# A change to a kernel

A Trainium2 kernel in raw Bass for eight cores. Each change is traced through the code before it is run; then its result is given, and at the end why.

## The inputs

From the reference program:

~~~python
kernel_name = 'mk_dlrm_tower_d1_rec_r8_aa4b4a'
~~~

The reference program's inputs, by name, type and shape, before any split over the cores:

~~~text
dense_ctx: float32 [1024, 16]
ids: int32 [1024, 32]
tbl_0: float32 [12500, 32]
tbl_1: float32 [1000, 32]
tbl_2: float32 [125000, 32]
tbl_3: float32 [1250, 32]
tbl_4: float32 [125000, 32]
tbl_5: float32 [1250, 32]
tbl_6: float32 [1000, 32]
tbl_7: float32 [1250, 32]
tbl_8: float32 [1000, 32]
tbl_9: float32 [125000, 32]
tbl_10: float32 [125000, 32]
tbl_11: float32 [125000, 32]
tbl_12: float32 [1000, 32]
tbl_13: float32 [12500, 32]
tbl_14: float32 [1250, 32]
tbl_15: float32 [12500, 32]
tbl_16: float32 [125000, 32]
tbl_17: float32 [12500, 32]
tbl_18: float32 [12500, 32]
tbl_19: float32 [12500, 32]
tbl_20: float32 [12500, 32]
tbl_21: float32 [1000, 32]
tbl_22: float32 [12500, 32]
tbl_23: float32 [1000, 32]
tbl_24: float32 [12500, 32]
tbl_25: float32 [1250, 32]
tbl_26: float32 [12500, 32]
tbl_27: float32 [1000, 32]
tbl_28: float32 [1250, 32]
tbl_29: float32 [1250, 32]
tbl_30: float32 [1250, 32]
tbl_31: float32 [1250, 32]
W_top1: float32 [272, 512]
b_top1: float32 [512]
W_top2: float32 [512, 256]
b_top2: float32 [256]
W_top3: float32 [256, 1]
L0_rec_filter_0: float32 [1, 1024, 128]
L0_rec_filter_1: float32 [1, 4096, 128]
~~~

## The kernel

This version passes the check below.

~~~python
from contextlib import ExitStack
import numpy as np
import concourse.bass as bass
from concourse import mybir
P = 128
F32 = mybir.dt.float32
F32R = mybir.dt.float32r
I32 = mybir.dt.int32
U32 = mybir.dt.uint32
ALU = mybir.AluOpType
ACT = mybir.ActivationFunctionType
AX = mybir.AxisListType.X
CORES = 8
BATCH = 1024
FIELDS = 32
DIM = 32
UNITS = 128
DENSE = 16
HID1, HID2 = 512, 256
ROWS = BATCH // CORES
GATHER_ROWS = P // FIELDS
GATHERS = ROWS // GATHER_ROWS
SLABS = 8
SLAB_ROWS = ROWS // SLABS
SLAB_GATHERS = SLAB_ROWS // GATHER_ROWS
COLS = SLAB_ROWS * DIM
TILES = COLS // P
TILE_DIM = DIM // TILES
SHIFTS = P // FIELDS
EARLY = 2
FULL = FIELDS // 2 // SHIFTS
LAST = FULL
LAST_FIELDS = FIELDS // 2
CHUNKS = FULL + 1
PAIR_COLS = FULL * P + LAST_FIELDS
BLOCKS = 3
BLOCK_K = BLOCKS * FIELDS
TWO = 2
FOLDS = FULL + TWO
GROUP = 4
TILE_STEPS = FIELDS // GROUP
STEPS = TILES * TILE_STEPS
MIX_BANKS = 6
ROLES = ["ADADADAD", "ADADAADA"] * 2
FIRST_ROLES = ["ADADADAD"] * 3 + ["ADADAADA"]
LAST_ROLES = ["ADADADAD", "ADADADAD", "ADADADDD", "ADADADAD"]
LAST_ADDS = 1
PROD_TILES = 4
MAX_A = max(r.count("A") for r in FIRST_ROLES + ROLES + LAST_ROLES)
EARLY_GATHERS = 5 * SLAB_GATHERS
ALL_TILES = SLABS * TILES
LAST_TILE = ALL_TILES - 1
def roles(tile):
    of_slab = FIRST_ROLES if tile < TILES else ROLES if tile < ALL_TILES - TILES else LAST_ROLES
    return of_slab[tile % TILES]
def a_steps(tile):
    return [k for k, r in enumerate(roles(tile)) if r == "A"]
def d_steps(tile):
    return [k for k, r in enumerate(roles(tile)) if r == "D"]
def prods_before(tile):
    return sum(len(a_steps(i)) for i in range(tile))
def macs_before(tile):
    return sum(len(d_steps(i)) for i in range(tile)) * GROUP
def sums_before(tile):
    return sum(len(a_steps(i)) - 1 for i in range(tile))
LEAD = {
    "x0": [29],
    "pairs": [50, 46, 42, 38, 34], "last high": [31], "last low": [29],
    "layer 1": [26, 23, 20, 17, 15], "finish": [12], "low": [11], "sum": [-7],
}
EARLY_LEAD = {
    1: LEAD | {"x0": [32], "multiply": [32, 31, 30, 29, 28], "copy": [30, 28, 26, 24, 22],
               "transpose": [28, 26, 24, 22, 20], "layer 1": [17, 16, 15, 14, 13], "finish": [9], "low": [8],
               "sum": [-17], "pairs": [], "last high": [], "last low": []},
}
LATER_LEAD = LEAD | {"multiply": [], "copy": [], "transpose": []}
FIRST_SUM_AT = 9
SUM2_AT, FIRST_SUM2_AT = 26, 10
ADD_AT, ADD_LAG = 3, 3
WARM_UP = 36
HALVES = 2
HALF_COLS = COLS // HALVES
HALF_TILES = TILES // HALVES
HALF_ROWS = SLAB_ROWS // HALVES
HALF_GATHERS = SLAB_GATHERS // HALVES
HALF_DIM = DIM // HALF_TILES
GROUPS = HALVES + SLABS - 1
VECTOR_COPIES = [1, 3]
W1_HIGH = [3, 5, 6]
W1_LOW = [2, 4, 5]
W0_LAST_AT = 3
W0_HIGH_AT, W0_LOW_AT = 8, 17
MLP_EARLY = [2, 1, 1]
W1_FIRST, W1_EARLY = 1, 4
def offsets_of_tables(rows):
    first = np.cumsum([0] + rows[:-1])
    return np.tile(first, GATHER_ROWS).astype(np.int32)[:, None]
def fold_rows():
    a, b = np.full((2, P, FOLDS), -1)
    for t in range(FOLDS):
        if t < FULL:
            m, s = np.divmod(np.arange(P), SHIFTS)
            other = (m + s + SHIFTS * t) % FIELDS
            used = np.full(P, True)
        else:
            block, which, m = np.unravel_index(np.arange(P), (P // FIELDS, TWO, LAST_FIELDS))
            other = m + LAST_FIELDS
            used = (block < BLOCKS) & (which == t - FULL)
        a[used, t] = (other * FIELDS + m)[used]
        mirrored = used & (other != m)
        b[mirrored, t] = (m * FIELDS + other)[mirrored]
    return a, b
def block_ones():
    column = np.arange(P)[:, None]
    return np.concatenate([column // TILE_DIM == np.arange(SLAB_ROWS), column // HALF_DIM == np.arange(HALF_ROWS)],
                          axis=1).astype(np.float32)
def column_rows():
    order = np.arange(ROWS).reshape(SLABS, SLAB_GATHERS, GATHER_ROWS)
    first = order[0].reshape(HALVES, HALF_GATHERS, GATHER_ROWS).transpose(0, 2, 1)
    return np.concatenate([first.reshape(-1), order[1:].transpose(0, 2, 1).reshape(-1)])
def group_of(tile):
    return tile // HALF_TILES if tile < TILES else HALVES - 1 + tile // TILES
def copied_by(n, half, t):
    if n > 0:
        return "scalar", HALVES * (CHUNKS - len(VECTOR_COPIES)) + (n - 1) * CHUNKS + t + 1
    mine = [c for c in range(CHUNKS) if (c in VECTOR_COPIES) == (t in VECTOR_COPIES)]
    return "vector" if t in VECTOR_COPIES else "scalar", half * len(mine) + mine.index(t) + 1
def turned_before(n):
    return 0 if n <= 0 else (HALVES + n - 1) * CHUNKS
def wait(engine, semaphore, count):
    if count > 0:
        engine.wait_ge(semaphore, count)
def due(step, work):
    for n in range(1, SLABS):
        for part, lead in enumerate(EARLY_LEAD.get(n, LATER_LEAD)[work]):
            if n * STEPS - lead == step and (work != "pairs" or part < chunks(n)):
                if not work.startswith("last") or has_last(n):
                    yield n, part
def has_last(n):
    return n >= EARLY and (n - EARLY) % TWO == 0
def chunks(n):
    return CHUNKS if has_last(n) else FULL
def pairs_before(n):
    return sum(chunks(m) for m in range(EARLY, n))
def lasts_before(n):
    return sum(has_last(m) for m in range(EARLY, n))
def cur1_before(n):
    return 0 if n <= 0 else HALVES + n - 1
def bank_taken(step):
    tile, k = divmod(step, TILE_STEPS)
    if k in a_steps(tile):
        return "A", prods_before(tile) + a_steps(tile).index(k) + 1
    return "D", macs_before(tile) + (d_steps(tile).index(k) + 1) * GROUP
def build_program(nc, dense_t, ids_t, table, fold_a_in, fold_b_in, w1_in, ones_in,
                  top1_in, top1_d_in, bias1_in, top2_in, bias2_in, top3_in, out):
    ctx = ExitStack()
    with ctx:
        def sb(name, shape, dt=F32):
            return ctx.enter_context(nc.sbuf_tensor(name, shape, dt))
        def ps(name):
            return ctx.enter_context(nc.psum_tensor(name, [P, 512], F32))
        def sem(name):
            return ctx.enter_context(nc.semaphore(name))
        ids_sb = sb("ids_sb", [P, GATHERS + 1], I32)
        idx = sb("idx", [P, GATHERS], I32)
        land = sb("land", [P, GATHERS, DIM])
        x0 = sb("x0", [P, SLABS - EARLY, TILES, FIELDS])
        x0_twice = sb("x0_twice", [P, EARLY, TILES, 2 * FIELDS])
        turning = sb("turning", [P, TILES, PAIR_COLS])
        ident = sb("ident", [P, P])
        base = sb("base", [P, 2, COLS])
        window = sb("window", [P, 2, FULL, COLS])
        base_last = sb("base_last", [BLOCK_K, 2, COLS])
        window_last = sb("window_last", [BLOCK_K, 2, COLS])
        pairs = sb("pairs", [P, 2, CHUNKS, COLS])
        pairs_last = sb("pairs_last", [BLOCK_K, COLS], F32R)
        fold_a = sb("fold_a", [P, FOLDS, UNITS])
        fold_b = sb("fold_b", [P, FOLDS, UNITS])
        tail_a = sb("tail_a", [LAST_FIELDS, UNITS])
        tail_b = sb("tail_b", [LAST_FIELDS, UNITS])
        w0 = sb("w0", [P, FOLDS, UNITS])
        w0_tail = sb("w0_tail", [LAST_FIELDS, UNITS])
        w0_last = sb("w0_last", [BLOCK_K, TWO, UNITS], F32R)
        cur1 = sb("cur1", [P, COLS])
        cur1_hi = sb("cur1_hi", [P, 2, COLS], F32R)
        cur1_lo = sb("cur1_lo", [P, 2, COLS], F32R)
        w1_hi = sb("w1_hi", [P, FIELDS * UNITS], F32R)
        w1_lo = sb("w1_lo", [P, FIELDS * UNITS], F32R)
        prod = sb("prod", [P, PROD_TILES, MAX_A, GROUP * UNITS])
        w1_raw = prod[:, 2:4, :, :].rearrange("p t a c -> p (t a c)")
        part = sb("part", [P, 2, GROUP * UNITS])
        folded = sb("folded", [P, 2 * UNITS])
        cur2 = sb("cur2", [P, 2, UNITS])
        acc2 = sb("acc2", [P, 2, UNITS])
        ones = sb("ones", [P, SLAB_ROWS + HALF_ROWS])
        sum1 = sb("sum1", [P, ROWS])
        sum2 = sb("sum2", [P, ROWS])
        dense = sb("dense", [DENSE, ROWS])
        top1 = sb("top1", [P, 2, HID1])
        top1_d = sb("top1_d", [DENSE, HID1])
        top2 = sb("top2", [P, HID1 // P, HID2])
        top3 = sb("top3", [P, HID2 // P])
        bias1 = sb("bias1", [P, HID1 // P])
        bias2 = sb("bias2", [P, HID2 // P])
        h1 = sb("h1", [P, HID1 // P, ROWS])
        h2 = sb("h2", [P, HID2 // P, ROWS])
        y_sb = sb("y_sb", [1, ROWS])
        mix = [ps(f"mix{i}") for i in range(MIX_BANKS)]
        layer1_ps = ps("layer1_ps")
        sums_ps = ps("sums_ps")
        acc2_ps = sums_ps[:, ROWS:ROWS + UNITS]
        scratch = nc.dram_tensor("fields_scratch", (SLABS, 2 * FIELDS, COLS), F32, kind="Internal").ap()
        ids_loaded = sem("ids_loaded")
        idx_ready = sem("idx_ready")
        gathered_half = [sem(f"gathered_half{i}") for i in range(HALVES)]
        gathered = [None] + [sem(f"gathered{n}") for n in range(1, SLABS)]
        scratch_written = [sem(f"scratch_written{n}") for n in range(SLABS)]
        window_loaded = [sem(f"window_loaded{n}") for n in range(SLABS)]
        last_loaded = [sem(f"last_loaded{n}") for n in range(SLABS)]
        w1_loaded = [sem(f"w1_loaded{k}") for k in range(TILE_STEPS)]
        fold_loaded = sem("fold_loaded")
        last_fold_loaded = sem("last_fold_loaded")
        ones_loaded = sem("ones_loaded")
        mlp_loaded = sem("mlp_loaded")
        ident_steps = sem("ident_steps")
        w0_ready = sem("w0_ready")
        w0_high = sem("w0_high")
        w0_low = sem("w0_low")
        w1_high = sem("w1_high")
        w1_low = sem("w1_low")
        x0_twice_ready = sem("x0_twice_ready")
        x0_ready = sem("x0_ready")
        multiplied = sem("multiplied")
        transposed = sem("transposed")
        copied_scalar = sem("copied_scalar")
        copied_vector = sem("copied_vector")
        pairs_ready = sem("pairs_ready")
        last_high = sem("last_high")
        last_low = sem("last_low")
        layer1_done = sem("layer1_done")
        cur1_ready = sem("cur1_ready")
        lo_ready = sem("lo_ready")
        sum1_ready = sem("sum1_ready")
        mix_done = sem("mix_done")
        prods_done = sem("prods_done")
        macs_done = sem("macs_done")
        sums_done = sem("sums_done")
        folds_done = sem("folds_done")
        last_folded = sem("last_folded")
        last_summed = sem("last_summed")
        acc2_added = sem("acc2_added")
        sum2_done = sem("sum2_done")
        sum2_ready = sem("sum2_ready")
        mlp_done = sem("mlp_done")
        h1_scalar = sem("h1_scalar")
        h1_vector = sem("h1_vector")
        h2_scalar = sem("h2_scalar")
        h2_vector = sem("h2_vector")
        y_ready = sem("y_ready")
        stored = sem("stored")
        block = ctx.enter_context(nc.Block())
        STEP_COLS = GROUP * UNITS
        row, slab = COLS, 2 * FIELDS * COLS
        N_MLP = 7
        def by_tile(ap):
            return ap.rearrange("p (j b d) -> p b j d", b=SLAB_ROWS, d=TILE_DIM)
        def by_row(ap):
            return ap.rearrange("p (b j d) -> p b j d", j=TILES, d=TILE_DIM)
        def mlp_bank(c):
            return mix[(SLABS * STEPS + c) % MIX_BANKS]
        def half_cols(half):
            return slice(half * HALF_COLS, (half + 1) * HALF_COLS)
        def half_by_tile(ap):
            return ap.rearrange("p (j b d) -> p b j d", b=HALF_ROWS, d=HALF_DIM)
        def half_by_row(ap):
            return ap.rearrange("p (b j d) -> p b j d", b=HALF_ROWS, d=HALF_DIM)
        def half_bank(half):
            return (layer1_ps if half == 0 else sums_ps)[:, 0:HALF_COLS]
        def landing(half, t):
            return mix[(half * CHUNKS + t) % MIX_BANKS][:, 0:HALF_COLS]
        def tiles_of(n, half):
            return slice(half * HALF_TILES, (half + 1) * HALF_TILES) if n == 0 else slice(0, TILES)
        def scale_of(n, j, h):
            return x0_twice[:, n, j, h:h + 1] if n < EARLY else x0[:, n - EARLY, j, h:h + 1]
        def x0_pairs(n, half, t):
            tiles = tiles_of(n, half)
            count = tiles.stop - tiles.start
            first = (n * TILES + tiles.start) * 2 * FIELDS
            row_of = [EARLY * TILES * 2 * FIELDS, P]
            by_tiles = [2 * FIELDS, count]
            if t < FULL:
                one = bass.AP(x0_twice, first, [row_of, by_tiles, [1, FIELDS], [0, SHIFTS]])
                other = bass.AP(x0_twice, first + SHIFTS * t, [row_of, by_tiles, [1, FIELDS], [1, SHIFTS]])
                to = turning[:, tiles, t * P:(t + 1) * P].rearrange("p j (m s) -> p j m s", s=SHIFTS)
            else:
                one = bass.AP(x0_twice, first, [row_of, by_tiles, [1, LAST_FIELDS]])
                other = bass.AP(x0_twice, first + LAST_FIELDS, [row_of, by_tiles, [1, LAST_FIELDS]])
                to = turning[:, tiles, FULL * P:]
            return to, one, other
        @block.sync
        def _(sp):
            sp.dma_start(ids_sb[:], ids_t).then_inc(ids_loaded, 16)
            sp.dma_start(fold_a[:, 0:FULL, :], fold_a_in[:, 0:FULL, :]).then_inc(fold_loaded, 16)
            sp.dma_start(tail_a[:], fold_a_in[0:LAST_FIELDS, FULL, :]).then_inc(fold_loaded, 16)
            def read_w1(k):
                cols = slice(k * STEP_COLS, (k + 1) * STEP_COLS)
                sp.dma_start(w1_raw[:, cols], w1_in[k, :, :]).then_inc(w1_loaded[k], 16)
            def write_fields(n):
                sp.wait_ge(gathered[n], 16 * SLAB_GATHERS)
                for copy in range(2):
                    rows = scratch[n, copy * FIELDS:(copy + 1) * FIELDS, :]
                    sp.dma_start(rows.rearrange("f (r g d) -> r f g d", r=GATHER_ROWS, d=DIM),
                                 land[:, n * SLAB_GATHERS:(n + 1) * SLAB_GATHERS, :]
                                 ).then_inc(scratch_written[n], 16)
            def fields(n, first, *dims):
                return bass.AP(scratch.tensor, n * slab + first * row, [*dims, [1, COLS]])
            def read_windows(n):
                sp.wait_ge(scratch_written[n], 16 * 2)
                wait(sp, pairs_ready, pairs_before(n - 1))
                sp.dma_start(base[:, n % 2, :],
                             fields(n, 0, [row, FIELDS], [0, SHIFTS])).then_inc(window_loaded[n], 16)
                for t in range(FULL):
                    sp.dma_start(window[:, n % 2, t, :],
                                 fields(n, SHIFTS * t, [row, FIELDS], [row, SHIFTS])).then_inc(window_loaded[n], 16)
            def read_last(n):
                two = [0 if n + 1 == SLABS else slab, TWO]
                if n + 1 < SLABS:
                    sp.wait_ge(scratch_written[n + 1], 16 * 2)
                for to, first in ((base_last, 0), (window_last, LAST_FIELDS)):
                    for block in range(BLOCKS):
                        sp.dma_start(to[block * FIELDS:(block + 1) * FIELDS, n // TWO % 2, :],
                                     fields(n, first, two, [row, LAST_FIELDS])).then_inc(last_loaded[n], 16)
            for k in range(W1_FIRST, W1_EARLY):
                read_w1(k)
            sp.wait_ge(gathered_half[0], 16 * HALF_GATHERS)
            for k in range(W1_EARLY, TILE_STEPS):
                read_w1(k)
            sp.dma_start(fold_a[:, FULL:, :], fold_a_in[:, FULL:, :]).then_inc(last_fold_loaded, 16)
            sp.dma_start(fold_b[:, FULL:, :], fold_b_in[:, FULL:, :]).then_inc(last_fold_loaded, 16)
            sp.dma_start(ones[:], ones_in).then_inc(ones_loaded, 16)
            for n in range(EARLY, SLABS):
                if has_last(n):
                    write_fields(n)
                read_windows(n)
                if has_last(n):
                    if n + 1 < SLABS:
                        write_fields(n + 1)
                    read_last(n)
                if n == EARLY:
                    sp.dma_start(dense[:], dense_t).then_inc(mlp_loaded, 16)
                    sp.dma_start(top1[:], top1_in).then_inc(mlp_loaded, 16)
                    sp.dma_start(top1_d[:], top1_d_in).then_inc(mlp_loaded, 16)
                    sp.dma_start(top2[:], top2_in).then_inc(mlp_loaded, 16)
                    sp.dma_start(top3[:], top3_in).then_inc(mlp_loaded, 16)
                    sp.dma_start(bias1[:], bias1_in).then_inc(mlp_loaded, 16)
                    sp.dma_start(bias2[:], bias2_in).then_inc(mlp_loaded, 16)
            sp.wait_ge(y_ready, 1)
            sp.dma_start(out, y_sb[:]).then_inc(stored, 16)
            sp.wait_ge(stored, 16)
        @block.gpsimd
        def _(pool):
            def gather(g):
                nc.gpsimd.indirect_dma_start(
                    out=land[:, g, :], out_offset=None, in_=table,
                    in_offset=bass.IndirectOffsetOnAxis(ap=idx[:, g:g + 1].bitcast(U32), axis=0),
                ).then_inc(gathered_half[g // HALF_GATHERS] if g < SLAB_GATHERS else gathered[g // SLAB_GATHERS], 16)
            def add_product(tile, i):
                products = len(a_steps(tile))
                mine = [prod[:, tile % PROD_TILES, a, :] for a in range(products)]
                total = part[:, tile % 2, :]
                if i == 0:
                    wait(pool, folds_done, 2 * (tile - 2) + 1)
                else:
                    pool.wait_ge(sums_done, sums_before(tile) + i)
                if i + 2 < products:
                    pool.wait_ge(prods_done, prods_before(tile) + i + 3)
                    nc.gpsimd.tensor_tensor(total, mine[1] if i == 0 else total, mine[i + 2],
                                            ALU.add).then_inc(sums_done, 1)
                else:
                    pool.wait_ge(macs_done, macs_before(tile + 1))
                    nc.gpsimd.tensor_tensor(total, total, mine[0], ALU.add).then_inc(sums_done, 1)
            def fold(tile, i):
                if i == 0:
                    wait(pool, folds_done, 2 * tile)
                    pool.wait_ge(sums_done, sums_before(tile + 1))
                    nc.gpsimd.tensor_tensor(folded[:], part[:, tile % 2, 0:2 * UNITS], part[:, tile % 2, 2 * UNITS:],
                                            ALU.add).then_inc(folds_done, 1)
                else:
                    pool.wait_ge(folds_done, 2 * tile + 1)
                    wait(pool, acc2_added, tile - 1)
                    nc.gpsimd.tensor_tensor(cur2[:, tile % 2, :], folded[:, 0:UNITS], folded[:, UNITS:],
                                            ALU.add).then_inc(folds_done, 1)
            def add_up(tile):
                additions = len(a_steps(tile)) - 1
                for i in range(additions):
                    add_product(tile, i)
                    if tile > 0 and i < 2:
                        fold(tile - 1, i)
            def add_up_last():
                for i in range(2):
                    fold(LAST_TILE - 1, i)
                for i in range(LAST_ADDS):
                    add_product(LAST_TILE, i)
            nc.gpsimd.memset(ident[:], 0.0).then_inc(ident_steps, 1)
            pool.wait_ge(ident_steps, 1)
            nc.gpsimd.affine_select(out=ident[:], in_=ident[:], compare_op=ALU.not_equal, fill=1.0,
                                    base=0, pattern=[[-1, P]], channel_multiplier=1).then_inc(ident_steps, 1)
            pool.wait_ge(ids_loaded, 16)
            nc.gpsimd.tensor_tensor(idx[:], ids_sb[:, 0:GATHERS],
                                    ids_sb[:, GATHERS:GATHERS + 1].to_broadcast([P, GATHERS]),
                                    ALU.add).then_inc(idx_ready, 1)
            pool.wait_ge(idx_ready, 1)
            for g in range(EARLY_GATHERS):
                gather(g)
            for tile in range(LAST_TILE):
                add_up(tile)
                if EARLY_GATHERS + tile < GATHERS:
                    gather(EARLY_GATHERS + tile)
            add_up_last()
        @block.scalar
        def _(act):
            act.dma_start(fold_b[:, 0:FULL, :], fold_b_in[:, 0:FULL, :]).then_inc(fold_loaded, 16)
            act.dma_start(tail_b[:], fold_b_in[0:LAST_FIELDS, FULL, :]).then_inc(fold_loaded, 16)
            for k in range(W1_FIRST):
                cols = slice(k * STEP_COLS, (k + 1) * STEP_COLS)
                act.dma_start(w1_raw[:, cols], w1_in[k, :, :]).then_inc(w1_loaded[k], 16)
            def round_w1(k):
                cols = slice(k * STEP_COLS, (k + 1) * STEP_COLS)
                act.wait_ge(w1_loaded[k], 16)
                nc.scalar.activation(w1_hi[:, cols], w1_raw[:, cols], ACT.Copy).then_inc(w1_high, 1)
            def round_w0():
                act.wait_ge(w0_ready, 3)
                nc.scalar.activation(w0_last[:], w0[0:BLOCK_K, FULL:, :], ACT.Copy).then_inc(w0_high, 1)
            def multiply(n, s):
                j, k = divmod(s, TILE_STEPS)
                tile = n * TILES + j
                i = a_steps(tile).index(k)
                if s == a_steps(tile)[0] and n >= EARLY:
                    act.wait_ge(x0_ready, n - EARLY + 1)
                if i == 0:
                    before = tile - PROD_TILES
                    wait(act, sums_done, sums_before(before + 1))
                act.wait_ge(mix_done, n * STEPS + s + 1)
                for u in range(GROUP):
                    cols = slice(u * UNITS, (u + 1) * UNITS)
                    h = k * GROUP + u
                    op = nc.scalar.activation(prod[:, tile % PROD_TILES, i, cols],
                                              mix[(n * STEPS + s) % MIX_BANKS][:, cols],
                                              ACT.Copy, scale=scale_of(n, j, h))
                op.then_inc(prods_done, 1)
            def round_last(n):
                act.wait_ge(pairs_ready, pairs_before(n) + CHUNKS)
                wait(act, layer1_done, cur1_before(n) if n > EARLY else 0)
                nc.scalar.activation(pairs_last[:], pairs[0:BLOCK_K, n % 2, LAST, :], ACT.Copy).then_inc(last_high, 1)
            def copy_pairs(n, half, t):
                act.wait_ge(transposed, turned_before(n) + half * CHUNKS + t + 1)
                k = P if t < FULL else LAST_FIELDS
                cols, came = (half_cols(half), landing(half, t)) if n == 0 else (slice(0, COLS), layer1_ps[:])
                nc.scalar.activation(pairs[0:k, n, t, cols], came[0:k, :], ACT.Copy).then_inc(copied_scalar, 1)
            def finish_first(half):
                came = half_bank(half)
                act.wait_ge(layer1_done, half + 1)
                nc.scalar.activation(cur1_hi[:, 0, half_cols(half)], came, ACT.Relu)
                nc.scalar.activation(half_by_row(cur1[:, half_cols(half)]), half_by_tile(came),
                                     ACT.Relu).then_inc(cur1_ready, 1)
            def finish_layer1(n):
                act.wait_ge(layer1_done, cur1_before(n) + 1)
                wait(act, mix_done, (n - 1) * STEPS)
                nc.scalar.activation(cur1_hi[:, n % 2, :], layer1_ps[:], ACT.Relu)
                act.wait_ge(sum1_ready, n)
                nc.scalar.activation(by_row(cur1[:]), by_tile(layer1_ps[:]), ACT.Relu).then_inc(cur1_ready, 1)
            rounded = 0
            for half in range(HALVES):
                for k in range(rounded, W1_HIGH[half]):
                    round_w1(k)
                rounded = W1_HIGH[half]
                if half > 0:
                    finish_first(half - 1)
                for t in range(CHUNKS):
                    if t not in VECTOR_COPIES:
                        copy_pairs(0, half, t)
            for k in range(rounded, W1_HIGH[HALVES]):
                round_w1(k)
            finish_first(HALVES - 1)
            for k in range(W1_HIGH[HALVES], TILE_STEPS):
                round_w1(k)
            for n in range(SLABS):
                for s in range(STEPS):
                    if s % TILE_STEPS in a_steps(n * TILES + s // TILE_STEPS):
                        multiply(n, s)
                    if n * STEPS + s == W0_HIGH_AT:
                        round_w0()
                    for later, t in due(n * STEPS + s, "copy"):
                        copy_pairs(later, 0, t)
                    for later, _ in due(n * STEPS + s, "last high"):
                        round_last(later)
                    for later, _ in due(n * STEPS + s, "finish"):
                        finish_layer1(later)
            act.wait_ge(sum2_done, GROUPS)
            nc.scalar.activation(sum2[:], sums_ps[:, 0:ROWS], ACT.Copy).then_inc(sum2_ready, 1)
            act.wait_ge(mlp_loaded, 16 * N_MLP)
            for c in range(0, HID1 // P, 2):
                act.wait_ge(mlp_done, c + 1)
                nc.scalar.activation(h1[:, c, :], mlp_bank(c)[:, 0:ROWS], ACT.Relu,
                                     bias=bias1[:, c:c + 1]).then_inc(h1_scalar, 1)
            act.wait_ge(mlp_done, HID1 // P + 1)
            nc.scalar.activation(h2[:, 0, :], mlp_bank(HID1 // P)[:, 0:ROWS], ACT.Relu,
                                 bias=bias2[:, 0:1]).then_inc(h2_scalar, 1)
            act.wait_ge(mlp_done, HID1 // P + HID2 // P + 1)
            nc.scalar.activation(y_sb[:], layer1_ps[0:1, 0:ROWS], ACT.Copy).then_inc(y_ready, 1)
        @block.vector
        def _(dve):
            def low_w1(k):
                cols = slice(k * STEP_COLS, (k + 1) * STEP_COLS)
                dve.wait_ge(w1_high, k + 1)
                nc.vector.tensor_tensor(w1_lo[:, cols], w1_raw[:, cols], w1_hi[:, cols].bitcast(F32),
                                        ALU.subtract).then_inc(w1_low, 1)
            def low_w0():
                dve.wait_ge(w0_high, 1)
                low = slice(2 * FIELDS, 3 * FIELDS)
                nc.vector.tensor_tensor(w0_last[low, :, :], w0[low, FULL:, :], w0_last[low, :, :].bitcast(F32),
                                        ALU.subtract).then_inc(w0_low, 1)
            def transpose_twice(n, half):
                if n == 0:
                    dve.wait_ge(gathered_half[half], 16 * HALF_GATHERS)
                else:
                    dve.wait_ge(gathered[n], 16 * SLAB_GATHERS)
                tiles = tiles_of(n, half)
                mine = land[:, n * SLAB_GATHERS + tiles.start:n * SLAB_GATHERS + tiles.stop, :]
                mine = mine.rearrange("p g (j d) -> p j g d", j=tiles.stop - tiles.start)
                for copy in range(2):
                    nc.vector.transpose(x0_twice[:, n, tiles, copy * FIELDS:(copy + 1) * FIELDS],
                                        mine).then_inc(x0_twice_ready, 1)
            def transpose_x0(n):
                if n < EARLY:
                    transpose_twice(n, 0)
                    return
                dve.wait_ge(gathered[n], 16 * SLAB_GATHERS)
                mine = land[:, n * SLAB_GATHERS:(n + 1) * SLAB_GATHERS, :]
                nc.vector.transpose(x0[:, n - EARLY, :, :],
                                    mine.rearrange("p g (j d) -> p j g d", j=TILES)).then_inc(x0_ready, 1)
            def multiply_columns(n, half, t):
                if t == 0:
                    dve.wait_ge(x0_twice_ready, 2 * (half + 1 if n == 0 else cur1_before(n) + 1))
                    wait(dve, transposed, turned_before(n))
                to, one, other = x0_pairs(n, half, t)
                nc.vector.tensor_tensor(to, one, other, ALU.mult).then_inc(multiplied, 1)
            def copy_first_pairs(half, t):
                dve.wait_ge(transposed, half * CHUNKS + t + 1)
                nc.vector.tensor_copy(pairs[:, 0, t, half_cols(half)], landing(half, t)).then_inc(copied_vector, 1)
            def multiply_pairs(n, i):
                if i == 0:
                    dve.wait_ge(window_loaded[n], 16 * (FULL + 1))
                    dve.wait_ge(layer1_done, cur1_before(n - 1))
                if i < FULL:
                    nc.vector.tensor_tensor(by_tile(pairs[:, n % 2, i, :]), by_row(window[:, n % 2, i, :]),
                                            by_row(base[:, n % 2, :]), ALU.mult).then_inc(pairs_ready, 1)
                else:
                    dve.wait_ge(last_loaded[n], 16 * 2 * BLOCKS)
                    two = n // TWO % 2
                    wait(dve, last_low, lasts_before(n))
                    nc.vector.tensor_tensor(by_tile(pairs[0:BLOCK_K, n % 2, LAST, :]), by_row(window_last[:, two, :]),
                                            by_row(base_last[:, two, :]), ALU.mult).then_inc(pairs_ready, 1)
            def split_last(n):
                dve.wait_ge(last_high, lasts_before(n) + 1)
                low = slice(FIELDS, 2 * FIELDS)
                nc.vector.tensor_tensor(pairs_last[low, :], pairs[low, n % 2, LAST, :],
                                        pairs_last[low, :].bitcast(F32), ALU.subtract).then_inc(last_low, 1)
            def split_first(half):
                cols = half_cols(half)
                dve.wait_ge(cur1_ready, half + 1)
                nc.vector.scalar_tensor_tensor(cur1_lo[:, 0, cols], half_bank(half), 0.0,
                                               cur1_hi[:, 0, cols].bitcast(F32),
                                               ALU.max, ALU.subtract).then_inc(lo_ready, 1)
            def split_low(n):
                dve.wait_ge(cur1_ready, cur1_before(n + 1))
                wait(dve, mix_done, (n - 1) * STEPS)
                nc.vector.scalar_tensor_tensor(cur1_lo[:, n % 2, :], layer1_ps[:], 0.0,
                                               cur1_hi[:, n % 2, :].bitcast(F32),
                                               ALU.max, ALU.subtract).then_inc(lo_ready, 1)
            def sum_layer1(n):
                dve.wait_ge(cur1_ready, cur1_before(n + 1))
                nc.vector.tensor_reduce(sum1[:, n * SLAB_ROWS:(n + 1) * SLAB_ROWS],
                                        cur1[:].rearrange("p (b d) -> p b d", d=DIM), AX,
                                        ALU.add).then_inc(sum1_ready, 1)
            def multiply_add(n, s):
                j, k = divmod(s, TILE_STEPS)
                tile = n * TILES + j
                i = d_steps(tile).index(k)
                if s == d_steps(tile)[0] and n >= EARLY:
                    dve.wait_ge(x0_ready, n - EARLY + 1)
                if i == 0:
                    dve.wait_ge(prods_done, prods_before(tile) + 1)
                dve.wait_ge(mix_done, n * STEPS + s + 1)
                for u in range(GROUP):
                    cols = slice(u * UNITS, (u + 1) * UNITS)
                    h = k * GROUP + u
                    so_far = prod[:, tile % PROD_TILES, 0, cols]
                    if i > 0:
                        dve.wait_ge(macs_done, macs_before(tile) + (i - 1) * GROUP + u + 1)
                    nc.vector.scalar_tensor_tensor(so_far, mix[(n * STEPS + s) % MIX_BANKS][:, cols],
                                                   scale_of(n, j, h), so_far,
                                                   ALU.mult, ALU.add).then_inc(macs_done, 1)
            def add_tile(tile):
                group = group_of(tile)
                first = tile == 0 or group_of(tile - 1) < group
                last = tile == LAST_TILE or group_of(tile + 1) > group
                so_far = acc2_ps
                to = acc2[:, group % 2, :] if last or tile == LAST_TILE - 1 else acc2_ps
                if tile == LAST_TILE:
                    dve.wait_ge(last_summed, 1)
                    cur2_tile = layer1_ps[:, 0:UNITS]
                    so_far = to
                else:
                    dve.wait_ge(folds_done, 2 * (tile + 1))
                    cur2_tile = cur2[:, tile % 2, :]
                if first:
                    wait(dve, sum2_done, group)
                    nc.vector.tensor_scalar(to, cur2_tile, 0.0, None, ALU.max).then_inc(acc2_added, 1)
                else:
                    dve.wait_ge(acc2_added, tile)
                    nc.vector.scalar_tensor_tensor(to, cur2_tile, 0.0, so_far, ALU.max, ALU.add).then_inc(acc2_added, 1)
            def fold_last():
                added = part[:, LAST_TILE % 2, :]
                dve.wait_ge(sums_done, sums_before(LAST_TILE) + LAST_ADDS)
                dve.wait_ge(folds_done, 2 * LAST_TILE)
                nc.vector.tensor_tensor(folded[:], added[:, 0:2 * UNITS], added[:, 2 * UNITS:],
                                        ALU.add).then_inc(last_folded, 1)
                dve.wait_ge(last_folded, 1)
                nc.vector.tensor_tensor(cur2[:, LAST_TILE % 2, :], folded[:, 0:UNITS], folded[:, UNITS:],
                                        ALU.add).then_inc(last_folded, 1)
            def fold_filter(parts):
                nc.vector.tensor_tensor(w0[:, parts, :], fold_a[:, parts, :], fold_b[:, parts, :],
                                        ALU.add).then_inc(w0_ready, 1)
            dve.wait_ge(fold_loaded, 16 * 4)
            fold_filter(slice(0, FULL))
            nc.vector.tensor_tensor(w0_tail[:], tail_a[:], tail_b[:], ALU.add).then_inc(w0_ready, 1)
            lowered = 0
            for half in range(HALVES):
                for k in range(lowered, W1_LOW[half]):
                    low_w1(k)
                lowered = W1_LOW[half]
                transpose_twice(0, half)
                for t in range(CHUNKS):
                    multiply_columns(0, half, t)
                if half > 0:
                    split_first(half - 1)
                for t in VECTOR_COPIES:
                    copy_first_pairs(half, t)
            for k in range(lowered, W1_LOW[HALVES]):
                low_w1(k)
            split_first(HALVES - 1)
            for k in range(W1_LOW[HALVES], TILE_STEPS):
                low_w1(k)
            for n in range(SLABS):
                for s in range(STEPS):
                    j, k = divmod(s, TILE_STEPS)
                    tile = n * TILES + j
                    if k in d_steps(tile):
                        multiply_add(n, s)
                    if k == ADD_AT and tile >= ADD_LAG:
                        add_tile(tile - ADD_LAG)
                    for later, _ in due(n * STEPS + s, "x0"):
                        transpose_x0(later)
                    if n * STEPS + s == W0_LAST_AT:
                        dve.wait_ge(last_fold_loaded, 32)
                        fold_filter(slice(FULL, FOLDS))
                    if n * STEPS + s == W0_LOW_AT:
                        low_w0()
                    if n * STEPS + s == FIRST_SUM_AT:
                        sum_layer1(0)
                    for later, t in due(n * STEPS + s, "multiply"):
                        multiply_columns(later, 0, t)
                    for later, i in due(n * STEPS + s, "pairs"):
                        multiply_pairs(later, i)
                    for later, _ in due(n * STEPS + s, "last low"):
                        split_last(later)
                    for later, _ in due(n * STEPS + s, "low"):
                        split_low(later)
                    for later, _ in due(n * STEPS + s, "sum"):
                        sum_layer1(later)
            for tile in range(ALL_TILES - ADD_LAG, LAST_TILE - 1):
                add_tile(tile)
            fold_last()
            add_tile(LAST_TILE - 1)
            add_tile(LAST_TILE)
            for c in range(1, HID1 // P, 2):
                dve.wait_ge(mlp_done, c + 1)
                nc.vector.tensor_scalar(h1[:, c, :], mlp_bank(c)[:, 0:ROWS], bias1[:, c:c + 1], 0.0,
                                        ALU.add, ALU.max).then_inc(h1_vector, 1)
            dve.wait_ge(mlp_done, HID1 // P + 2)
            nc.vector.tensor_scalar(h2[:, 1, :], mlp_bank(HID1 // P + 1)[:, 0:ROWS], bias2[:, 1:2], 0.0,
                                    ALU.add, ALU.max).then_inc(h2_vector, 1)
        @block.tensor
        def _(pe):
            def wait_copied(n, half, t):
                who, count = copied_by(n, half, t)
                pe.wait_ge(copied_vector if who == "vector" else copied_scalar, count)
            def transpose_columns(n, half, t):
                pe.wait_ge(multiplied, turned_before(n) + half * CHUNKS + t + 1)
                if n > 0 and t == 0:
                    pe.wait_ge(lo_ready, cur1_before(n))
                elif n > 0:
                    wait_copied(n, half, t - 1)
                elif half * CHUNKS + t >= MIX_BANKS:
                    wait_copied(0, 0, half * CHUNKS + t - MIX_BANKS)
                tiles = tiles_of(n, half)
                came = landing(half, t) if n == 0 else layer1_ps[:]
                k = P if t < FULL else LAST_FIELDS
                for i in range(tiles.stop - tiles.start):
                    op = nc.tensor.transpose(came[0:k, i * P:(i + 1) * P],
                                             turning[:, tiles.start + i, t * P:t * P + k], ident[:])
                op.then_inc(transposed, 1)
            def filter0(t):
                return w0[:, t, :] if t < FULL else w0_tail[:]
            def first_layer1(half, t):
                wait_copied(0, half, t)
                k = P if t < FULL else LAST_FIELDS
                op = nc.tensor.matmul(half_bank(half), filter0(t), pairs[0:k, 0, t, half_cols(half)],
                                      start=(t == 0), stop=(t == LAST))
                if t == LAST:
                    op.then_inc(layer1_done, 1)
            def layer1(n, t):
                if n < EARLY:
                    if t == 0:
                        wait_copied(n, 0, LAST)
                    k = P if t < FULL else LAST_FIELDS
                    op = nc.tensor.matmul(layer1_ps[:], filter0(t), pairs[0:k, n, t, :], start=(t == 0), stop=(t == LAST))
                    if t == LAST:
                        op.then_inc(layer1_done, 1)
                    return
                if t == 0:
                    pe.wait_ge(lo_ready, cur1_before(n))
                if t < FULL:
                    pe.wait_ge(pairs_ready, pairs_before(n) + t + 1)
                    nc.tensor.matmul(layer1_ps[:], filter0(t), pairs[:, n % 2, t, :], start=(t == 0), stop=False)
                else:
                    pe.wait_ge(last_low, lasts_before(n + 1))
                    nc.tensor.matmul(layer1_ps[:], w0_last[:, (n - EARLY) % TWO, :], pairs_last[:],
                                     start=False, stop=True).then_inc(layer1_done, 1)
            def layer2(n, s):
                j, k = divmod(s, TILE_STEPS)
                step = n * STEPS + s
                if n == 0 and k == 0 and j % HALF_TILES == 0:
                    pe.wait_ge(lo_ready, j // HALF_TILES + 1)
                elif s == 0:
                    pe.wait_ge(lo_ready, cur1_before(n + 1))
                if n == 0 and j == 0:
                    pe.wait_ge(w1_low, k + 1)
                if step >= MIX_BANKS:
                    who, count = bank_taken(step - MIX_BANKS)
                    pe.wait_ge(prods_done if who == "A" else macs_done, count)
                bank = mix[step % MIX_BANKS]
                hi, lo = cur1_hi[:, n % 2, j * P:(j + 1) * P], cur1_lo[:, n % 2, j * P:(j + 1) * P]
                cols = slice(k * STEP_COLS, (k + 1) * STEP_COLS)
                nc.tensor.matmul(bank[:], hi, w1_hi[:, cols], start=True, stop=False)
                nc.tensor.matmul(bank[:], hi, w1_lo[:, cols], start=False, stop=False)
                nc.tensor.matmul(bank[:], lo, w1_hi[:, cols], start=False, stop=True).then_inc(mix_done, 1)
            def sum_layer2(group):
                if group < HALVES:
                    tiles, rows, first, count = (group + 1) * HALF_TILES, ones[:, SLAB_ROWS:], group * HALF_ROWS, HALF_ROWS
                else:
                    slab = group - HALVES + 1
                    tiles, rows, first, count = (slab + 1) * TILES, ones[:, 0:SLAB_ROWS], slab * SLAB_ROWS, SLAB_ROWS
                pe.wait_ge(acc2_added, tiles)
                nc.tensor.matmul(sums_ps[:, first:first + count], acc2[:, group % 2, :], rows,
                                 start=True, stop=True).then_inc(sum2_done, 1)
            pe.wait_ge(ident_steps, 2)
            for _ in range(WARM_UP):
                nc.tensor.transpose(sums_ps[:, 0:P], ident[:], ident[:])
            for half in range(HALVES):
                for t in range(CHUNKS):
                    transpose_columns(0, half, t)
                if half == 0:
                    pe.wait_ge(w0_ready, 2)
                for t in range(CHUNKS):
                    first_layer1(half, t)
            for n in range(SLABS):
                for s in range(STEPS):
                    for later, t in due(n * STEPS + s, "transpose"):
                        transpose_columns(later, 0, t)
                    for later, t in due(n * STEPS + s, "layer 1"):
                        if later == EARLY and t == 0:
                            pe.wait_ge(w0_low, 1)
                        layer1(later, t)
                    if n == 1 and s == FIRST_SUM2_AT:
                        pe.wait_ge(ones_loaded, 16)
                        sum_layer2(0)
                    if n > 0 and s == SUM2_AT:
                        sum_layer2(HALVES - 2 + n)
                    layer2(n, s)
            def mlp1(c, part, weights, moving):
                return nc.tensor.matmul(mlp_bank(c)[:, 0:ROWS], weights, moving, start=(part == 0), stop=(part == 2))
            def begin_mlp1(chunks):
                for c in chunks:
                    who, count = bank_taken(SLABS * STEPS - MIX_BANKS + c)
                    pe.wait_ge(prods_done if who == "A" else macs_done, count)
                    mlp1(c, 0, top1[:, 0, hidden1[c]], sum1[:])
                    mlp1(c, 1, top1_d[:, hidden1[c]], dense[:])
            def sum_last_tile():
                products, total = len(a_steps(LAST_TILE)), layer1_ps[:, 0:UNITS]
                slots = [*range(LAST_ADDS + 2, products), 0]
                for i in slots:
                    if i > 0:
                        pe.wait_ge(prods_done, prods_before(LAST_TILE) + i + 1)
                    for u in range(GROUP):
                        if i == 0:
                            pe.wait_ge(macs_done, macs_before(ALL_TILES) - GROUP + u + 1)
                        nc.tensor.matmul(total, ident[:], prod[:, LAST_TILE % PROD_TILES, i, u * UNITS:(u + 1) * UNITS],
                                         start=(i == slots[0] and u == 0), stop=False)
                pe.wait_ge(last_folded, 2)
                nc.tensor.matmul(total, ident[:], cur2[:, LAST_TILE % 2, :],
                                 start=False, stop=True).then_inc(last_summed, 1)
            hidden1 = [slice(c * P, (c + 1) * P) for c in range(HID1 // P)]
            pe.wait_ge(mlp_loaded, 16 * N_MLP)
            pe.wait_ge(sum1_ready, SLABS)
            pe.wait_ge(lo_ready, cur1_before(SLABS))
            begun = np.cumsum([0] + MLP_EARLY)
            begin_mlp1(range(begun[0], begun[1]))
            sum_last_tile()
            begin_mlp1(range(begun[1], begun[2]))
            sum_layer2(GROUPS - 1)
            begin_mlp1(range(begun[2], begun[3]))
            pe.wait_ge(sum2_ready, 1)
            for c, units in enumerate(hidden1):
                mlp1(c, 2, top1[:, 1, units], sum2[:]).then_inc(mlp_done, 1)
            pe.wait_ge(prods_done, prods_before(ALL_TILES))
            pe.wait_ge(macs_done, macs_before(ALL_TILES))
            for i in range(HID1 // P):
                pe.wait_ge(h1_scalar if i % 2 == 0 else h1_vector, i // 2 + 1)
                for c in range(HID2 // P):
                    op = nc.tensor.matmul(mlp_bank(HID1 // P + c)[:, 0:ROWS], top2[:, i, c * P:(c + 1) * P], h1[:, i, :],
                                          start=(i == 0), stop=(i == HID1 // P - 1))
                    if i == HID1 // P - 1:
                        op.then_inc(mlp_done, 1)
            for i in range(HID2 // P):
                pe.wait_ge(h2_scalar if i == 0 else h2_vector, 1)
                op = nc.tensor.matmul(layer1_ps[0:1, 0:ROWS], top3[:, i:i + 1], h2[:, i, :],
                                      start=(i == 0), stop=(i == HID2 // P - 1))
            op.then_inc(mlp_done, 1)
def kernel(**inputs):
    import concourse.bacc as bacc
    from concourse.bass_utils import run_bass_kernel_spmd
    tables = [np.asarray(inputs[f"tbl_{f}"]) for f in range(FIELDS)]
    ids = np.asarray(inputs["ids"]).reshape(CORES, GATHERS, GATHER_ROWS, FIELDS)
    ids = ids.transpose(0, 2, 3, 1).reshape(CORES, P, GATHERS)
    offsets = np.broadcast_to(offsets_of_tables([len(t) for t in tables]), (CORES, P, 1))
    ids = np.concatenate([ids, offsets], axis=2)
    order = column_rows()
    dense = np.asarray(inputs["dense_ctx"]).reshape(CORES, ROWS, DENSE)[:, order].transpose(0, 2, 1)
    filter0 = np.asarray(inputs["L0_rec_filter_0"])[0]
    filter0 = np.concatenate([filter0, np.zeros((1, UNITS), filter0.dtype)])
    fold_a, fold_b = fold_rows()
    filter1 = np.asarray(inputs["L0_rec_filter_1"]).reshape(FIELDS, UNITS, UNITS)
    top1 = np.asarray(inputs["W_top1"])
    shared = {
        "table": np.concatenate(tables),
        "fold_a": filter0[fold_a],
        "fold_b": filter0[fold_b],
        "w1": filter1.transpose(1, 0, 2).reshape(UNITS, TILE_STEPS, GROUP * UNITS).transpose(1, 0, 2),
        "ones": block_ones(),
        "top1": top1[:2 * P].reshape(2, P, HID1).transpose(1, 0, 2),
        "top1_dense": top1[2 * P:],
        "bias1": np.asarray(inputs["b_top1"]).reshape(HID1 // P, P).T,
        "top2": np.asarray(inputs["W_top2"]).reshape(HID1 // P, P, HID2).transpose(1, 0, 2),
        "bias2": np.asarray(inputs["b_top2"]).reshape(HID2 // P, P).T,
        "top3": np.asarray(inputs["W_top3"]).reshape(HID2 // P, P).T,
    }
    shared = {name: np.ascontiguousarray(a) for name, a in shared.items()}
    split = {"dense_t": np.ascontiguousarray(dense), "ids_t": np.ascontiguousarray(ids)}
    nc = bacc.Bacc("TRN2", target_bir_lowering=False)
    ap = {}
    for name, a in shared.items():
        ap[name] = nc.dram_tensor(f"in_{name}", a.shape, mybir.dt.from_np(a.dtype), kind="ExternalInput").ap()
    for name, a in split.items():
        ap[name] = nc.dram_tensor(f"in_{name}", a.shape[1:], mybir.dt.from_np(a.dtype), kind="ExternalInput").ap()
    out = nc.dram_tensor("out_y", (1, ROWS), F32, kind="ExternalOutput").ap()
    build_program(nc, ap["dense_t"], ap["ids_t"], ap["table"], ap["fold_a"], ap["fold_b"],
                  ap["w1"], ap["ones"], ap["top1"], ap["top1_dense"], ap["bias1"], ap["top2"], ap["bias2"],
                  ap["top3"], out)
    shared = {f"in_{name}": a for name, a in shared.items()}
    maps = [dict(shared, **{f"in_{name}": a[core] for name, a in split.items()}) for core in range(CORES)]
    result = run_bass_kernel_spmd(nc, maps, core_ids=list(range(CORES)))
    back = np.argsort(order)
    return np.concatenate([result.results[core]["out_y"].reshape(ROWS, 1)[back] for core in range(CORES)])
~~~

## The check

Each version is built for the chip and then run in the instruction-level simulator with its race detector on. The run must end, and the outputs must be finite and agree with the reference within bounds. A version can fail by a data race, a semaphore race, a deadlock, NaN or inf, wrong values, a read of memory that it has not written, or a refusal by the build. The simulator fills memory that was never written with NaN and refuses most reads of bytes that still belong to an earlier tile. The race detector takes semaphore waits and drains, with what follows from them, as order. Queue order serves between TensorE's matmuls and transposes, except in the row-tile case below; on another engine it does not order a compute instruction's write after an earlier compute instruction's read, whatever the distance. It also counts as data races, when nothing orders them, two engines on one PSUM bank and 32-partition quadrant, reads included; two matmuls from different row tiles of one tiling mode into one bank and quadrant; and two Pool instructions in which different Q7 cores both read or both write the same 16 partitions, the cores being counted from each operand's start partition. A wait on an engine's compute instruction covers its earlier compute instructions. Most reads of SBUF or PSUM bytes last written under another tensor's name are refused, padding included.

## Change 1, to the kernel above

~~~diff
--- before.py
+++ after.py
@@ -50,6 +50,8 @@
 EARLY_GATHERS = 5 * SLAB_GATHERS
 ALL_TILES = SLABS * TILES
 LAST_TILE = ALL_TILES - 1
+BY_DMA = ALL_TILES - 2
+HALF_SLOTS = 2
 def roles(tile):
     of_slab = FIRST_ROLES if tile < TILES else ROLES if tile < ALL_TILES - TILES else LAST_ROLES
     return of_slab[tile % TILES]
@@ -61,8 +63,11 @@
     return sum(len(a_steps(i)) for i in range(tile))
 def macs_before(tile):
     return sum(len(d_steps(i)) for i in range(tile)) * GROUP
+def additions(tile):
+    products = len(a_steps(tile))
+    return products - HALF_SLOTS - 1 if tile < BY_DMA else products - 1
 def sums_before(tile):
-    return sum(len(a_steps(i)) - 1 for i in range(tile))
+    return sum(additions(i) for i in range(tile))
 LEAD = {
     "x0": [29],
     "pairs": [50, 46, 42, 38, 34], "last high": [31], "last low": [29],
@@ -244,6 +249,7 @@
         mix_done = sem("mix_done")
         prods_done = sem("prods_done")
         macs_done = sem("macs_done")
+        slots_added = [sem(f"slots_added{i}") for i in range(2)]
         sums_done = sem("sums_done")
         folds_done = sem("folds_done")
         last_folded = sem("last_folded")
@@ -390,15 +396,33 @@
                     wait(pool, acc2_added, tile - 1)
                     nc.gpsimd.tensor_tensor(cur2[:, tile % 2, :], folded[:, 0:UNITS], folded[:, UNITS:],
                                             ALU.add).then_inc(folds_done, 1)
-            def add_up(tile):
-                additions = len(a_steps(tile)) - 1
-                for i in range(additions):
-                    add_product(tile, i)
-                    if tile > 0 and i < 2:
-                        fold(tile - 1, i)
+            def add_slots(tile):
+                slots = prod[:, tile % PROD_TILES, 0:2 * HALF_SLOTS, :].rearrange("p a c -> p (a c)")
+                half = HALF_SLOTS * GROUP * UNITS
+                pool.wait_ge(prods_done, prods_before(tile) + 2 * HALF_SLOTS)
+                pool.wait_ge(macs_done, macs_before(tile + 1))
+                nc.gpsimd.dma_start(slots[:, 0:half], slots[:, half:], accum_op=ALU.add
+                                    ).then_inc(slots_added[tile % 2], 16)
+            def add_rest(tile):
+                mine = [prod[:, tile % PROD_TILES, a, :] for a in range(len(a_steps(tile)))]
+                total = part[:, tile % 2, :]
+                pool.wait_ge(slots_added[tile % 2], 16 * (tile // 2 + 1))
+                wait(pool, folds_done, 2 * (tile - 2) + 1)
+                nc.gpsimd.tensor_tensor(total, mine[0], mine[1], ALU.add).then_inc(sums_done, 1)
+                for i, more in enumerate(mine[2 * HALF_SLOTS:]):
+                    pool.wait_ge(prods_done, prods_before(tile) + 2 * HALF_SLOTS + i + 1)
+                    pool.wait_ge(sums_done, sums_before(tile) + i + 1)
+                    nc.gpsimd.tensor_tensor(total, total, more, ALU.add).then_inc(sums_done, 1)
+                for i in range(2):
+                    fold(tile, i)
             def add_up_last():
+                before = BY_DMA
+                add_product(before, 0)
+                add_rest(before - 1)
+                for i in range(1, additions(before)):
+                    add_product(before, i)
                 for i in range(2):
-                    fold(LAST_TILE - 1, i)
+                    fold(before, i)
                 for i in range(LAST_ADDS):
                     add_product(LAST_TILE, i)
             nc.gpsimd.memset(ident[:], 0.0).then_inc(ident_steps, 1)
@@ -412,8 +436,10 @@
             pool.wait_ge(idx_ready, 1)
             for g in range(EARLY_GATHERS):
                 gather(g)
-            for tile in range(LAST_TILE):
-                add_up(tile)
+            for tile in range(BY_DMA):
+                add_slots(tile)
+                if tile > 0:
+                    add_rest(tile - 1)
                 if EARLY_GATHERS + tile < GATHERS:
                     gather(EARLY_GATHERS + tile)
             add_up_last()
~~~

### Trace

1. The hunks in diff order.
- `BY_DMA = ALL_TILES - 2` and `HALF_SLOTS = 2` are added.
- `additions(tile)` is added and `sums_before` now sums it, which moves every threshold on `sums_done`.
- Two semaphores `slots_added[0..1]` are added.
- `add_up` becomes `add_slots` (an accumulating DMA inside `prod`) plus `add_rest` (Pool adds into `part`, then two folds).
- `add_up_last` now covers the rest of tile 29, tile 30 and the start of tile 31.
- The main Pool loop runs over `range(BY_DMA)`, with the rest of a tile one trip late.

2. Constants. COLS = 16*32 = 512, TILES = 4, ALL_TILES = 32, LAST_TILE = 31, BY_DMA = 30. "ADADADAD" has A at 0, 2, 4, 6, so four products. "ADADAADA" has A at 0, 2, 4, 5, 7, so five. "ADADADDD" has three. Tile 30 is LAST_ROLES[2], three products; tiles 28, 29 and 31 have four. `additions` is therefore 1 for a four-product tile below 30, 2 for a five-product tile, 2 for tile 30. Every tile below 30 has at least four products, so slots 0..3 exist.

3. The DMA operand. `slots` is `prod[:, tile % 4, 0:4, :]` flattened to [128, 2048] fp32. Destination columns are 0..1023 and source columns 1024..2047, disjoint and contiguous, 4096 bytes per partition. The Trainium skill's DMA page allows accumulation only from GpSimd, which is the issuer here, and both sides are SBUF with the same dtype. Legal as printed.

4. Who writes those bytes before the DMA? Slots 0..3 come from ScalarE; `pool.wait_ge(prods_done, prods_before(tile) + 2 * HALF_SLOTS)` covers the fourth product. Slot 0 also takes VectorE's accumulation, and `macs_done >= macs_before(tile + 1)` covers its last write. The single increment after four activations is on the last one, which covers the earlier three. The fifth product goes to slot 4, outside the DMA. Closed.

5. Can two DMAs confuse one semaphore? Trip 0 issues tile 0 on `slots_added[0]`. Trip 1 issues tile 1 on `slots_added[1]`, then `add_rest(0)` waits for 16. Trip 2 issues tile 2 on `slots_added[0]`, already waited to 16. In a middle trip, tile 14 issues on `slots_added[0]` after `add_rest(12)` waited for 16*7 = 112. On the last trip, tile 29 is issued on index 1 after `add_rest(27)` waited for 16*14. Each semaphore has one DMA in flight, and the full count is waited for, as the DMA page requires.

6. Is a `prod` slot reused too early? `multiply` for tile t waits for `sums_before(t - 3)`, which is all additions of tile t-4. For t = 4 that is `sums_before(1)` = 1, given by `add_rest(0)`, whose first add follows the DMA wait. A five-product tile gives its second increment on the add that reads slot 4. VectorE's slot 0 writes follow through `prods_done`. The last such use is t = 31, waiting for tile 27's additions, which are complete in normal order before tile 30's begin. Closed.

7. Could the one-trip lag deadlock? `add_rest(t)` runs after `add_slots(t+1)`, which needs tile t+1's products and macs. ScalarE reaches tile t+4 before it needs tile t's sums. VectorE at tile t+3, step 3, calls `add_tile(t)`, needing folds of t, which need only tile t+1 finished. `fold(t, 1)` needs `acc2_added >= t-1`, supplied by `add_tile(t-2)` during tile t+1. No cycle.

8. `part` and the folds in regular trips. Tile 0: one add into `part[:, 0]`, `sums_done` = 1, then `fold(0, 0)` waits for `sums_before(1)` = 1, which only that add can supply. For tile 3 (five products) `sums_before(3)` = 3; the adds raise it to 4 and 5, with a wait for 4 between them, and the fold waits for 5. Overwriting `part[:, tile % 2]` waits for `folds_done >= 2*(tile-2)+1`, the fold that read it. Good while additions are issued in tile order.

9. The tail breaks that order: `add_product(before, 0)` for tile 30 is issued before `add_rest(before - 1)` for tile 29. Let S = `sums_before(29)`. After the main loop, whose last `add_rest` is tile 28, `sums_done` is S.
- `add_product(30, 0)` waits for `folds_done >= 57` and `prods_done >= prods_before(30) + 3`, writes `part[:, 0]`, and raises `sums_done` to S+1.
- `add_rest(29)` waits for `slots_added[1] >= 240` and `folds_done >= 55`, writes `part[:, 1]` and raises it to S+2. Tile 29 has four products, so `mine[4:]` is empty and no sum wait follows.
- `fold(29, 0)` waits for `folds_done >= 58` and for `sums_done >= sums_before(30)`.

10. What is `sums_before(30)`? S + `additions(29)` = S+1. Does any wait cover the S+2 increment before `fold(29, 0)` reads `part[:, 1]`? The S+1 value is already supplied by tile 30's first add, on `part[:, 0]`. The 58th fold increment belongs to `fold(28, 1)`, also earlier. The DMA semaphore precedes the writing add. So the read of `part[:, 1, ...]` directly follows its writer on Pool with no wait covering that writer's completion. Queue order is no cover: the check takes waits and drains as order outside TensorE, and the GPSIMD page says an instruction's completion gates only what waits on its semaphore. Each core does serve its own partitions here, but that page states no completion fence for its pipeline.

11. Remaining tail. `add_product(30, 1)` waits for `sums_before(30) + 1` = S+2, so it does follow both adds; it comes after the folds and cannot help them. It raises the count to S+3 = `sums_before(31)`, and `fold(30, 0)` waits for S+3. Tile 31's first add waits for `folds_done >= 59`, the fold of tile 29. VectorE's `fold_last` waits for `sums_before(31) + 1` = S+4, correct.

12. Is it a semaphore race instead? All `sums_done` increments come from Pool in order, and each threshold names a fixed one. The wait simply names the wrong addition. The count is reached, so nothing hangs. The forecast is an unordered write then read of `part[:, 1]` between `add_rest(29)` and `fold(29, 0)`, on every schedule, with the DMA part of the change sound.

Verdict before the run: it fails with a data race (chance of passing: 5 in 100).

### Result

The version failed with a data race.

~~~text
RaceCondition: Single-core race (core 0)
READ(part) without proper synchronization with prior op WRITE(part) which is Pool instruction #172, but this READ is only synchronized with Pool instructions through #171.
Prior Instruction I-651 :  PL TensorTensor wait:S[folds_done]>=55 out=[dt.float32@part_set+512:[[1024, 128], [1, 512]]] in=[dt.float32@prod_set+2560:[[10240, 128], [1, 512]], dt.float32@prod_set+3072:[[10240, 128], [1, 512]]] op=AluOpType.add  update:S[sums_done]++1
Current Instruction I-654 :  PL TensorTensor wait:S[sums_done]>=43 out=[dt.float32@folded_set:[[256, 128], [1, 256]]] in=[dt.float32@part_set+512:[[1024, 128], [1, 256]], dt.float32@part_set+768:[[1024, 128], [1, 256]]] op=AluOpType.add  update:S[folds_done]++1
~~~

## Trying a fix

Steps 9 and 10 found it: I-651 is tile 29's add, raising `sums_done` to 44, and I-654 is `fold(29, 0)`, waiting only for 43, which tile 30's early add supplies. Issuing tile 29's rest first makes 43 name its add, matching `sums_before`.

~~~diff
--- before.py
+++ after.py
@@ -418,7 +418,6 @@
             def add_up_last():
                 before = BY_DMA
-                add_product(before, 0)
                 add_rest(before - 1)
-                for i in range(1, additions(before)):
+                for i in range(additions(before)):
                     add_product(before, i)
                 for i in range(2):
~~~

`add_rest(29)` now raises `sums_done` to 43 before its fold waits for it. Tile 30's two adds give 44 and 45, the counts its second add and fold await, and tile 31 gives 46. `fold(29, 1)` needs only `acc2_added` 28, which VectorE supplies without tile 30's sums, so no cycle appears. The remaining risk is a fault in the accumulating DMA's ordering or in the later tail that this race hid; the counts recounted there hold. Chance of passing: 92 in 100.

The patched version passed the check.

The pass confirms that the reordered tail clears the race and that the accumulating DMA and the later tail hold under the check; the patched version was not run on a chip. The patch cures the fault. It gives up tile 30's first addition ahead of the wait for tile 29's DMA. Keeping that order could instead be done with a wait in `fold(29, 0)` for one more `sums_done`, or with an explicit drain before its read.

## Why change 1 failed

The check's rule decides: outside TensorE, a wait or drain must order the read after the write. In the starting kernel every addition of a tile was issued before the next tile's first, so `sums_before` named the right one.

For a chip it is unclear: both instructions cover partitions 0 to 127, so each Q7 core reads its own, and the GPSIMD page's measured stale read concerns a different core.

The trace in hindsight. The forecast was right, and steps 9 and 10 decided it. The 44 for the uncovered write is recounted from the code; the message does not print it. The patched version keeps the accumulating DMA, the two `slots_added` semaphores and the one-trip lag, so its pass bears out steps 3 to 7 for the check. Step 11's remark that the later wait for S+2 comes after the folds of tile 29 also holds. The trace named no second fault, and none showed.

To carry over. When additions of different tiles are reordered on one queue but share a running counter, recount which instruction supplies each threshold. A wait computed from tile-order totals can be met by another tile's addition.
